# A change to a kernel

A Trainium2 kernel in raw Bass. Each change is traced through the code before it is run; then its result is given, and at the end why.

## The inputs

The reference program's inputs, by name, type and shape:

~~~text
L0_attn_x: float32 [4, 1024, 512]
L0_attn_wq: float32 [512, 512]
L0_attn_wk: float32 [512, 128]
L0_attn_wv: float32 [512, 128]
L0_attn_wo: float32 [512, 512]
L0_attn_gq: float32 [1, 4, 128]
L0_attn_gk: float32 [1, 128]
L0_ffn_gate_w: float32 [32, 512]
L0_ffn_bias: float32 [32]
L0_ffn_w_gate: float32 [32, 256, 512]
L0_ffn_w_up: float32 [32, 256, 512]
L0_ffn_w_down: float32 [32, 512, 256]
L0_ffn_sg: float32 [256, 512]
L0_ffn_su: float32 [256, 512]
L0_ffn_sd: float32 [512, 256]
~~~

## The kernel

This version passes the check below. Parts that the changes do not touch are left out, as marked.

~~~python
from contextlib import ExitStack
import numpy as np
import concourse.bass as bass
from concourse import mybir
F32 = mybir.dt.float32
F32R = mybir.dt.float32r
BF16 = mybir.dt.bfloat16
I32 = mybir.dt.int32
U32 = mybir.dt.uint32
ALU = mybir.AluOpType
ACT = mybir.ActivationFunctionType
AX = mybir.AxisListType
P = 128
B, SEQ, D = 4, 1024, 512
TOK = B * SEQ
NT = TOK // P
KB = D // P
E, TOPK, FF = 32, 6, 256
FB = FF // P
CAP = 192
HALF = CAP // 2
ROUTE_SCALE = 1.5
H, DH = 4, 128
# ... lines 24 to 34 stand in the diff
RING = 9
WGU, WDN = KB * 2 * FF, FB * D
WALL = WGU + WDN
NO_SLOT = 4000.0
SWIGLU_LIMIT = 10.0
LN_EPS, RMS_EPS = 1e-5, 1e-6
def split_products(pe, out, hi_lo_weights, hi_lo_moving, first, last):
    wh, wl = hi_lo_weights
    mh, ml = hi_lo_moving
    pe.matmul(out, wh, mh, start=first, stop=False)
    pe.matmul(out, wh, ml, start=False, stop=False)
    return pe.matmul(out, wl, mh, start=False, stop=last)
# ... lines 47 to 51 left out
def allocate_kept(nc, ctx):
    k = Kept()
    k.ffn_semaphores = []
    def sb(name, shape, dt):
        return ctx.enter_context(nc.sbuf_tensor(name, shape, dt))
# ... lines 57 to 63 left out
    k.shared_hi = sb("shared_hi", [P, WALL], F32R)
    k.shared_lo = sb("shared_lo", [P, WALL], F32R)
    k.router = sb("router", [P, KB, 3, E], F32R)
# ... lines 67 to 71 left out
def setup(nc, a, k, htab, accs):
    with ExitStack() as ctx:
        sb = lambda name, shape, dt: ctx.enter_context(nc.sbuf_tensor(name, shape, dt))
        sem = lambda name: ctx.enter_context(nc.semaphore(name))
# ... lines 76 to 81 left out
        zeros = sb("zeros", [HALF, ROW], F32)
        no_weights = sb("no_weights", [P, KB, E], F32)
        loaded, zeroed, dumps = sem("setup_loaded"), sem("setup_zeroed"), sem("setup_dumps")
        hi_ready = sem("setup_hi")
        with nc.Block() as block:
# ... lines 87 to 100 left out
            def _(pool):
                pool.memset(k.ones_bf[:, :], 1.0)
                pool.memset(no_weights[:, :, :], 0.0)
                pool.memset(k.ln_eps[:, :], LN_EPS)
                pool.memset(k.rms_eps[:, :], RMS_EPS)
                pool.memset(zeros[:, :], 0.0).then_inc(zeroed, 1)
            @block.scalar
            def _(act):
# ... lines 109 to 117 left out
                act.activation(k.wo_hi[:, :, :], raw_wo[:, :, :], ACT.Copy).then_inc(hi_ready, 1)
            @block.vector
            def _(dve):
                dve.wait_ge(hi_ready, 1)
                for lo, raw, hi in ((k.router[:, :, 1, :], raw_router[:, :, :], k.router[:, :, 0, :]),
                                    (k.shared_lo[:, :], raw_shared[:, :], k.shared_hi[:, :]),
# ... lines 124 to 130 stand in the diff
        sem = lambda name: own_semaphore(nc, k, f"{name}{n}")
        x = [sb(f"d_x{u}_", [P, GT, D], F32) for u in range(2)]
        h = [sb(f"d_h{u}_", [P, GT, D], F32) for u in range(2)]
        y = [sb(f"d_y{u}_", [P, GT, D], F32) for u in range(2)]
        stats = sb("d_stats", [P, GT, 6], F32)
# ... lines 136 to 143 stand in the diff
        in_lo = [sb(f"d_in_lo{u}_", [P, FB, GTOK], F32R) for u in range(2)]
        ps_t = [pb(f"d_ps_t{i}_") for i in range(2)]
        ps_gate = [pb(f"d_ps_gate{b}_") for b in range(FB)]
        ps_up = [pb(f"d_ps_up{b}_") for b in range(FB)]
        ps_down = [pb(f"d_ps_down{i}_") for i in range(2)]
        lg_t = sb("d_lg_t", [3 * E, GTOK], F32)
        x_loaded = [[sem(f"d_x_loaded{u}{m}_") for m in range(2)] for u in range(2)]
        h_stored = [sem(f"d_h_stored{u}_") for u in range(2)]
        y_stored = [sem(f"d_y_stored{u}_") for u in range(2)]
        stats_ready, std_ready, h_ready = sem("d_stats_ready"), sem("d_std_ready"), sem("d_h_ready")
        t_ready, t_hi, t_lo = sem("d_t_ready"), sem("d_t_hi"), sem("d_t_lo")
        lg_ready, lg_out, lg_turned, lg_taken = sem("d_lg_ready"), sem("d_lg_out"), sem("d_lg_turned"), sem("d_lg_taken")
        gu_ready, silu_ready, mul_ready = sem("d_gu_ready"), sem("d_silu_ready"), sem("d_mul_ready")
        ihi_ready, ilo_ready = sem("d_ihi_ready"), sem("d_ilo_ready")
        d_ready, y_done = sem("d_d_ready"), sem("d_y_done")
        gu_hi = k.shared_hi[:, 0:WGU].rearrange("p (k c) -> p k c", k=KB)
        gu_lo = k.shared_lo[:, 0:WGU].rearrange("p (k c) -> p k c", k=KB)
# ... lines 161 to 167 stand in the diff
            def _(sp):
                def load(g, u, m):
                    sp.dma_start(x[u][:, 2 * m:2 * m + 2, :], half(src, g, m)).then_inc(x_loaded[u][m], 16)
                for u in range(2):
                    sp.sem_inc(h_stored[u], 16)
                    sp.sem_inc(y_stored[u], 16)
                    for m in range(2):
# ... lines 175 to 198 stand in the diff
                    act.wait_ge(stats_ready, g + 1)
                    act.activation(std[u][:, :], mv[u][:, :, 1], ACT.Sqrt, bias=k.ln_eps[:, :]).then_inc(std_ready, 1)
                def turn(g, u):
                    for c in range(KB):
                        act.wait_ge(t_ready, 4 * g + c + 1)
                        act.activation(ht_hi[u][:, c, :], ps_t[c % 2][:, :], ACT.Copy).then_inc(t_hi, 1)
                    act.wait_ge(lg_ready, g + 1)
                    act.activation(lg_t[:, :], ps_t[0][0:3 * E, :], ACT.Copy).then_inc(lg_out, 1)
                def inner(g, u, b):
                    act.wait_ge(gu_ready, 2 * g + b + 1)
# ... lines 209 to 229 stand in the diff
                dve.sem_inc(mul_ready, 2)
                dve.sem_inc(y_done, 2)
                def take_stats(i, u):
                    for m in range(2):
                        dve.wait_ge(x_loaded[u][m], 16 * i + 16)
# ... lines 235 to 249 left out
                def turn(g, u):
                    for c in range(KB):
                        dve.wait_ge(t_hi, 4 * g + c + 1)
                        dve.tensor_tensor(ht_lo[u][:, c, :], ps_t[c % 2][:, :], ht_hi[u][:, c, :].bitcast(F32),
                                          ALU.subtract).then_inc(t_lo, 1)
                def take_logits(g):
                    dve.wait_ge(lg_turned, g + 1)
                    dve.tensor_scalar(logits[:, bass.ds(g * GT, GT), :],
                                      ps_t[1][:, 0:GT * 3 * E].rearrange("p (j c) -> p j c", j=GT)[:, :, 0:2 * E],
                                      1.0, None, ALU.mult).then_inc(lg_taken, 1)
                def inner(g, u, b):
                    dve.wait_ge(silu_ready, 2 * g + b + 1)
                    dve.tensor_tensor(inter[b][:, :], silu[b][:, :], ps_up[b][:, :], ALU.mult)
                    dve.drain()
                    dve.tensor_scalar(inter[b][:, :], inter[b][:, :], SWIGLU_LIMIT, -SWIGLU_LIMIT,
                                      ALU.min, ALU.max).then_inc(mul_ready, 1)
# ... lines 266 to 278 stand in the diff
                    def add_residual(j):
                        dve.wait_ge(d_ready, 4 * g + j + 1)
# ... lines 281 to 301 stand in the diff
                    pe.wait_ge(t_lo, 4 * g + c + 1)
                    for j in range(GT):
                        got = pe.transpose(ps_t[c % 2][:, j * P:(j + 1) * P], h[u][:, j, c * P:(c + 1) * P],
                                           k.ident[:, :])
                    got.then_inc(t_ready, 1)
                def router(g, u):
                    pe.wait_ge(t_lo, 4 * g + 4 + 2)
# ... lines 309 to 320 left out
                def gate_up(g, u, b):
                    pe.wait_ge(mul_ready, 2 * g + b + 1)
# ... lines 323 to 326 left out
                    got.then_inc(gu_ready, 1)
                def down(g, u, j, b):
                    pe.wait_ge(ilo_ready, 2 * g + b + 1)
                    if b == 0:
                        pe.wait_ge(y_done, 4 * g + j + 1)
                    tok = slice(j * P, (j + 1) * P)
                    got = split_products(pe, ps_down[j % 2][:, :], (in_hi[u][:, b, tok], in_lo[u][:, b, tok]),
# ... lines 334 to 370 stand in the diff
        sem = lambda name: own_semaphore(nc, k, f"{name}{n}")
# ... lines 372 to 406 stand in the diff
        counted, code_done = sem("r_counted"), sem("r_code_d")
        hots, ida, tabbed, tab_done = sem("r_hots"), sem("r_ida"), sem("r_tabbed"), sem("r_tab")
        turned = sem("r_turned")
        flat = lambda t: t[:, :, :].rearrange("p t e -> p (t e)")
        per_token = lambda ap: ap.rearrange("p (t o) -> p t o", o=1).to_broadcast(wide)
# ... lines 412 to 429 stand in the diff
                act.activation(t2[:, :, :], t1[:, :, :], ACT.Abs)
                act.drain()
# ... lines 432 to 475 stand in the diff
                dve.scalar_tensor_tensor(t4[:, :, :], t5[:, :, :], float(TOPK), t3[:, :, :], ALU.is_le, ALU.mult)
                dve.drain()
# ... lines 478 to 491 stand in the diff
                    dve.tensor_copy(by_expert(t2)[:, :, i * NT // 2:(i + 1) * NT // 2],
# ... lines 493 to 498 stand in the diff
                for i in range(2):
                    dve.tensor_tensor(t5[:, i * NT // 2:(i + 1) * NT // 2, :],
                                      ps_cum[i][:, :].rearrange("p (t e) -> p t e", e=E),
                                      by_expert(t4)[:, :, i * NT // 2:(i + 1) * NT // 2].rearrange("p e t -> p t e"),
                                      ALU.add)
                dve.drain()
# ... lines 505 to 538 stand in the diff
                dve.tensor_copy(idx[:, :], ps_cum[0][0:HALF, 0:2 * E])
# ... lines 540 to 548 stand in the diff
                    pe.matmul(ps_cum[i][:, :], k.upto_bf[:, :], cols, start=True, stop=True)
# ... lines 550 to 560 stand in the diff
                with pe.Fori(1, NT // 2 - 1) as i:
                    body(i, 0)
# ... lines 563 to 569 stand in the diff
        sb = lambda name, shape, dt: ctx.enter_context(nc.sbuf_tensor(f"{name}{n}", shape, dt))
        pb = lambda name: ctx.enter_context(nc.psum_tensor(f"{name}{n}", [P, 512], F32))
        sem = lambda name: own_semaphore(nc, k, f"{name}{n}")
        raw = [sb(f"e_raw{u}_", [P, WALL], F32) for u in range(2)]
        w_hi = [sb(f"e_w_hi{u}_", [P, WALL], F32R) for u in range(2)]
# ... lines 575 to 581 left out
        silu = sb("e_silu", [HALF, 2, FF], F32)
        inter = sb("e_inter", [HALF, 2, FF], F32)
        in_hi = sb("e_in_hi", [P, FB * CAP], F32R)
        in_lo = sb("e_in_lo", [P, FB * CAP], F32R)
        y = [[sb(f"e_y{u}{q}_", [HALF, D], F32) for q in range(2)] for u in range(2)]
        ps_t = [pb(f"e_ps_t{i}_") for i in range(2)]
        ps_gu = [pb(f"e_ps_gu{q}_") for q in range(2)]
        ps_in = pb("e_ps_in")
        ps_down = [pb(f"e_ps_down{q}_") for q in range(2)]
# ... lines 591 to 594 left out
        t_ready, t_hi, t_lo, col_done = sem("e_t_ready"), sem("e_t_hi"), sem("e_t_lo"), sem("e_col_done")
        gu_ready, silu_ready, mul_ready = sem("e_gu_ready"), sem("e_silu_ready"), sem("e_mul_ready")
        in_turned, ihi_ready, ilo_ready = sem("e_in_turned"), sem("e_ihi_ready"), sem("e_ilo_ready")
        d_ready, y_ready = sem("e_d_ready"), sem("e_y_ready")
# ... lines 599 to 815 left out
def attention(nc, a, k, src, dst):
    softmax_scale = DH ** -0.5
    HK = H + 1
    half = DH // 2
    with ExitStack() as ctx:
        sb = lambda name, shape, dt: ctx.enter_context(nc.sbuf_tensor(name, shape, dt))
        sem = lambda name: ctx.enter_context(nc.semaphore(name))
# ... lines 823 to 849 left out
        wide = [ctx.enter_context(nc.psum_tensor(f"a_wide{i}", [P, SEQ], F32)) for i in range(2)]
        bank = [ctx.enter_context(nc.psum_tensor(f"a_bank{i}", [P, 512], F32)) for i in range(4)]
        ps_t = [wide[0][:, 0:512], wide[0][:, 512:1024]]
# ... lines 853 to 856 left out
        loaded, seen = sem("a_loaded"), sem("a_seen_by_gpsimd")
        x_loaded = [sem(f"a_x_loaded{u}") for u in range(2)]
        stats_ready, std_ready, h_ready = sem("a_stats"), sem("a_std_ready"), sem("a_h_ready")
        t_ready, t_hi, t_lo = sem("a_t_ready"), sem("a_t_hi"), sem("a_t_lo")
# ... lines 861 to 867 left out
        out_ready, y_done = sem("a_out_ready"), sem("a_y_done")
        r_loaded = [sem(f"a_r_loaded{u}") for u in range(2)]
        y_stored = [sem(f"a_y_stored{u}") for u in range(2)]
# ... lines 871 to 899 left out
                def store(b, s):
                    row = sp.snap(b * SEQ + s * P)
                    sp.wait_ge(y_done, tiles0(b) + s + 1 + 1)
                    sp.dma_start(dst[bass.ds(row, P), :], res[s % 2][:, :]).then_inc(y_stored[s % 2], 16)
# ... lines 904 to 929 left out
                def root(b, j):
                    act.wait_ge(stats_ready, tiles0(b) + j + 1)
                    act.activation(std[j % 2][:, :], mv[j % 2][:, 1:2], ACT.Sqrt, bias=k.ln_eps[:, :]).then_inc(std_ready, 1)
                def turn(b, j):
                    act.wait_ge(t_ready, tiles0(b) + j + 1)
                    act.activation(ht[0][j % 2][:, :, :].rearrange("p k t -> p (k t)"), ps_t[j % 2],
                                   ACT.Copy).then_inc(t_hi, 1)
# ... lines 937 to 1015 left out
                def take_stats(b, j):
                    dve.wait_ge(x_loaded[j % 2], b * 16 * (NQ // 2) + 16 * (j // 2) + 16)
                    dve.bn_stats(stats[j % 2][:, :], x[j % 2][:, :])
# ... lines 1019 to 1023 left out
                def normalise(j):
                    dve.tensor_scalar(h[j % 2][:, :], x[j % 2][:, :], mv[j % 2][:, 0:1], rstd[j % 2][:, :],
                                      ALU.subtract, ALU.mult).then_inc(h_ready, 1)
                def turn(b, j):
                    dve.wait_ge(t_hi, tiles0(b) + j + 1)
                    dve.tensor_tensor(ht[1][j % 2][:, :, :].rearrange("p k t -> p (k t)"), ps_t[j % 2],
                                      ht[0][j % 2][:, :, :].rearrange("p k t -> p (k t)").bitcast(F32),
                                      ALU.subtract).then_inc(t_lo, 1)
# ... lines 1032 to 1092 left out
                def add_residual(b, s):
                    u = s % 2
                    dve.wait_ge(r_loaded[u], b * 16 * (NQ // 2) + 16 * (s // 2) + 16)
                    dve.wait_ge(out_ready, tiles0(b) + s + 1)
                    dve.tensor_tensor(res[u][:, :], ps_y, res[u][:, :], ALU.add).then_inc(y_done, 1)
# ... lines 1098 to 1187 left out
                def turn(b, j):
                    pe.wait_ge(h_ready, tiles0(b) + j + 1)
                    for c in range(KB):
                        got = pe.transpose(ps_t[j % 2][:, c * P:(c + 1) * P], h[j % 2][:, c * P:(c + 1) * P], k.ident[:, :])
                    got.then_inc(t_ready, 1)
# ... lines 1193 to 1292 left out
def build_program(nc, a, out):
    with ExitStack() as ctx:
        k = allocate_kept(nc, ctx)
        htab = nc.dram_tensor("htab", [ROWS, ROW], F32).ap()
        x1 = nc.dram_tensor("x_after_ffn", [ROWS, D], F32).ap()
        x2 = nc.dram_tensor("x_after_attention", [TOK, D], F32).ap()
        slot_dram = nc.dram_tensor("slot_table", [E * CAP], F32).ap()
# ... lines 1300 to 1308 stand in the diff
        ffn(1, x2, out)
def constants():
    tok = np.arange(TOK).reshape(NT, P)
# ... lines 1312 to 1320 stand in the diff
    turn = lambda t: np.ascontiguousarray(t.astype(np.float32).reshape(NQ, P, DH // 2).transpose(1, 0, 2))
    return {
        "ident": np.eye(P, dtype=np.float32),
# ... lines 1324 to 1333 stand in the diff
    }
def laid_out(x, wq, wk, wv, wo, gq, gk, gate_w, bias, w_gate, w_up, w_down, sg, su, sd):
    rows = lambda w, blocks: w.reshape(blocks, P, -1).transpose(1, 0, 2)
    whole = lambda g, u, d: np.concatenate(
        [rows(np.concatenate([g.T, u.T], 1), KB).reshape(P, WGU), rows(d.T, FB).reshape(P, WDN)], 1)
# ... lines 1339 to 1363 left out
    got = run_bass_kernel_spmd(nc, [arrays], core_ids=[0])
    return got.results[0]["out"][0:TOK].reshape(B, SEQ, D)
~~~

## The check

Each version is built for the chip and then run in the instruction-level simulator with its race detector on. The run must end, and the outputs must be finite and agree with the reference within bounds. A version can fail by a data race, a semaphore race, a deadlock, NaN or inf, wrong values, a read of memory that it has not written, or a refusal by the build. The simulator fills memory that was never written with NaN and refuses most reads of bytes that still belong to an earlier tile. The race detector takes semaphore waits and drains, with what follows from them, as order. Queue order serves between TensorE's matmuls and transposes, except in the row-tile case below; on another engine it does not order a compute instruction's write after an earlier compute instruction's read, whatever the distance. It also counts as data races, when nothing orders them, two engines on one PSUM bank and 32-partition quadrant, reads included; two matmuls from different row tiles of one tiling mode into one bank and quadrant; and two Pool instructions in which different Q7 cores both read or both write the same 16 partitions, the cores being counted from each operand's start partition. A wait on an engine's compute instruction covers its earlier compute instructions. Most reads of SBUF or PSUM bytes last written under another tensor's name are refused, padding included.

## Change 1, to the kernel above

~~~diff
--- before.py
+++ after.py
@@ -24,11 +24,14 @@
 GT = 4
 G = NT // GT
 GTOK = GT * P
+GA = 5
+HT_OF = {5: 1, 6: 0, 7: 2}
 SA, SB_ = 12, 16
 ROW = D + E
 DUMP = TOK
 ROWS = TOK + HALF
 EG = 8
+GE = E // EG
 NQ = SEQ // P
 HEADS = NQ * H
 EXP_AHEAD, SCORES_AHEAD = 5, 6
@@ -124,7 +127,7 @@
                                     (k.wqkv_lo[:, :, :], raw_qkv[:, :, :], k.wqkv_hi[:, :, :]),
                                     (k.wo_lo[:, :, :], raw_wo[:, :, :], k.wo_hi[:, :, :])):
                     dve.tensor_tensor(lo, raw, hi.bitcast(F32), ALU.subtract)
-def dense_ffn(nc, k, n, src, acc, htab, logits):
+def dense_ffn(nc, k, n, src, acc, htab, logits, ht_hi, ht_lo):
     with ExitStack() as ctx:
         sb = lambda name, shape, dt: ctx.enter_context(nc.sbuf_tensor(f"{name}{n}", shape, dt))
         pb = lambda name: ctx.enter_context(nc.psum_tensor(f"{name}{n}", [P, 512], F32))
@@ -136,8 +139,6 @@
         mv = [sb(f"d_mv{u}_", [P, GT, 2], F32) for u in range(2)]
         std = [sb(f"d_std{u}_", [P, GT], F32) for u in range(2)]
         rstd = [sb(f"d_rstd{u}_", [P, GT], F32) for u in range(2)]
-        ht_hi = [sb(f"d_ht_hi{u}_", [P, KB, GTOK], F32R) for u in range(2)]
-        ht_lo = [sb(f"d_ht_lo{u}_", [P, KB, GTOK], F32R) for u in range(2)]
         silu = [sb(f"d_silu{b}_", [P, GTOK], F32) for b in range(FB)]
         inter = [sb(f"d_inter{b}_", [P, GTOK], F32) for b in range(FB)]
         in_hi = [sb(f"d_in_hi{u}_", [P, FB, GTOK], F32R) for u in range(2)]
@@ -161,7 +162,7 @@
         dn_hi = k.shared_hi[:, WGU:].rearrange("p (k c) -> p k c", k=FB)
         dn_lo = k.shared_lo[:, WGU:].rearrange("p (k c) -> p k c", k=FB)
         group = lambda ap, g: ap[bass.ds(g * GTOK, GTOK), :].rearrange("(j p) d -> p j d", p=P)
-        last = G // 2 - 1
+        whole = GA // 2
         half = lambda ap, g, m: ap[bass.ds(g * GTOK + m * (GTOK // 2), GTOK // 2), :].rearrange("(j p) d -> p j d", p=P)
         with nc.Block() as block:
             @block.sync
@@ -175,24 +176,27 @@
                         load(u, u, m)
                 sp.wait_ge(h_ready, 1)
                 sp.dma_start(group(htab, 0)[:, :, 0:D], h[0][:, :, :]).then_inc(h_stored[0], 16)
-                def body(i, u, ahead=True, load_next=True):
+                def body(i, u, load_last=False):
                     g = 2 * i + u
-                    if ahead:
-                        sp.wait_ge(h_ready, g + 2)
-                        sp.dma_start(group(htab, g + 1)[:, :, 0:D], h[1 - u][:, :, :]).then_inc(h_stored[1 - u], 16)
+                    sp.wait_ge(h_ready, g + 2)
+                    sp.dma_start(group(htab, g + 1)[:, :, 0:D], h[1 - u][:, :, :]).then_inc(h_stored[1 - u], 16)
+                    if load_last:
+                        load(g + 3, 1 - u, 0)
+                        load(g + 3, 1 - u, 1)
                     for m in range(2):
                         sp.wait_ge(y_done, 4 * g + 2 * m + 2 + 2)
-                        if load_next:
-                            load(g + 2, u, m)
+                        load(g + 2, u, m)
                     sp.dma_start(group(acc, g), y[u][:, :, :]).then_inc(y_stored[u], 16)
-                with sp.Fori(0, last) as i:
+                with sp.Fori(0, whole) as i:
                     body(i, 0)
                     body(i, 1)
-                body(last, 0, load_next=False)
-                body(last, 1, ahead=False, load_next=False)
+                body(whole, 0, load_last=True)
+                for g in range(GA + 1, G):
+                    sp.wait_ge(h_ready, g + 1)
+                    sp.dma_start(group(htab, g)[:, :, 0:D], h[g % 2][:, :, :]).then_inc(h_stored[g % 2], 16)
                 for u in range(2):
                     sp.wait_ge(h_stored[u], 16 * (G // 2 + 1))
-                    sp.wait_ge(y_stored[u], 16 * (G // 2 + 1))
+                    sp.wait_ge(y_stored[u], 16 * ((GA + 1 - u) // 2 + 1))
             @block.scalar
             def _(act):
                 def root(g, u):
@@ -209,21 +213,22 @@
                     act.activation(silu[b][:, :], ps_gate[b][:, :], ACT.Silu).then_inc(silu_ready, 1)
                     act.wait_ge(mul_ready, 2 * g + b + 1 + 2)
                     act.activation(in_hi[u][:, b, :], inter[b][:, :], ACT.Copy).then_inc(ihi_ready, 1)
-                def body(i, u, ahead=True):
+                def body(i, u):
                     g = 2 * i + u
                     inner(g, u, 0)
-                    if ahead:
-                        root(g + 1, 1 - u)
+                    root(g + 1, 1 - u)
                     inner(g, u, 1)
-                    if ahead:
-                        turn(g + 1, 1 - u)
+                    turn(g + 1, 1 - u)
                 root(0, 0)
                 turn(0, 0)
-                with act.Fori(0, last) as i:
+                with act.Fori(0, whole) as i:
                     body(i, 0)
                     body(i, 1)
-                body(last, 0)
-                body(last, 1, ahead=False)
+                body(whole, 0)
+                for g in range(GA + 1, G):
+                    root(g, g % 2)
+                for g in range(GA + 1, G):
+                    turn(g, HT_OF[g])
             @block.vector
             def _(dve):
                 dve.sem_inc(t_lo, 2)
@@ -266,13 +271,11 @@
                     dve.wait_ge(ihi_ready, 2 * g + b + 1)
                     dve.tensor_tensor(in_lo[u][:, b, :], inter[b][:, :], in_hi[u][:, b, :].bitcast(F32),
                                       ALU.subtract).then_inc(ilo_ready, 1)
-                def body(i, u, ahead=True):
+                def body(i, u):
                     g = 2 * i + u
-                    if ahead:
-                        take_stats(i + u, 1 - u)
+                    take_stats(i + u, 1 - u)
                     inner(g, u, 0)
-                    if ahead:
-                        normalise(i + u, 1 - u)
+                    normalise(i + u, 1 - u)
                     take_logits(g)
                     inner(g, u, 1)
                     dve.wait_ge(y_stored[u], 16 * i + 16)
@@ -281,21 +284,26 @@
                         dve.scalar_tensor_tensor(y[u][:, j, :], ps_down[j % 2][:, :], 0.5, x[u][:, j, :],
                                                  ALU.mult, ALU.add).then_inc(y_done, 1)
                     for j in range(GT):
-                        if ahead:
-                            dve.wait_ge(t_hi, 4 * g + 4 + j + 1)
-                            dve.tensor_tensor(ht_lo[1 - u][:, j, :], ps_t[j % 2][:, :],
-                                              ht_hi[1 - u][:, j, :].bitcast(F32), ALU.subtract).then_inc(t_lo, 1)
+                        dve.wait_ge(t_hi, 4 * g + 4 + j + 1)
+                        dve.tensor_tensor(ht_lo[1 - u][:, j, :], ps_t[j % 2][:, :],
+                                          ht_hi[1 - u][:, j, :].bitcast(F32), ALU.subtract).then_inc(t_lo, 1)
                         if j:
                             add_residual(j - 1)
                     add_residual(GT - 1)
                 take_stats(0, 0)
                 normalise(0, 0)
                 turn(0, 0)
-                with dve.Fori(0, last) as i:
+                with dve.Fori(0, whole) as i:
                     body(i, 0)
                     body(i, 1)
-                body(last, 0)
-                body(last, 1, ahead=False)
+                body(whole, 0)
+                for g in range(GA + 1, G):
+                    take_stats(g // 2, g % 2)
+                    normalise(g // 2, g % 2)
+                for g in range(GA + 1, G):
+                    take_logits(g - 1)
+                    turn(g, HT_OF[g])
+                take_logits(G - 1)
             @block.tensor
             def _(pe):
                 def turn(g, u, c):
@@ -334,37 +342,41 @@
                                          (dn_hi[:, b, :], dn_lo[:, b, :]), b == 0, b == FB - 1)
                     if b == FB - 1:
                         got.then_inc(d_ready, 1)
-                def body(i, u, ahead=True):
+                def body(i, u):
                     g = 2 * i + u
                     gate_up(g, u, 0)
                     turn_logits(g)
                     gate_up(g, u, 1)
-                    if ahead:
-                        pe.wait_ge(h_ready, g + 2)
-                        pe.wait_ge(lg_taken, g + 1)
-                        turn(g + 1, 1 - u, 0)
-                        turn(g + 1, 1 - u, 1)
+                    pe.wait_ge(h_ready, g + 2)
+                    pe.wait_ge(lg_taken, g + 1)
+                    turn(g + 1, 1 - u, 0)
+                    turn(g + 1, 1 - u, 1)
                     down(g, u, 0, 0)
                     down(g, u, 1, 0)
                     for j in range(2):
                         down(g, u, j, 1)
-                        if ahead:
-                            turn(g + 1, 1 - u, j + 2)
+                        turn(g + 1, 1 - u, j + 2)
                     for j in range(2, GT):
                         for b in range(FB):
                             down(g, u, j, b)
-                    if ahead:
-                        router(g + 1, 1 - u)
+                    router(g + 1, 1 - u)
                 pe.wait_ge(h_ready, 1)
                 for c in range(KB):
                     turn(0, 0, c)
                 router(0, 0)
-                with pe.Fori(0, last) as i:
+                with pe.Fori(0, whole) as i:
                     body(i, 0)
                     body(i, 1)
-                body(last, 0)
-                body(last, 1, ahead=False)
-def route(nc, a, k, n, htab, logits, slot_dram, slots):
+                body(whole, 0)
+                for g in range(GA + 1, G):
+                    turn_logits(g - 1)
+                    pe.wait_ge(h_ready, g + 1)
+                    pe.wait_ge(lg_taken, g)
+                    for c in range(KB):
+                        turn(g, g % 2, c)
+                    router(g, HT_OF[g])
+                turn_logits(G - 1)
+def route(nc, a, k, n, src, acc, htab, logits, ht_hi, ht_lo, slot_dram, slots):
     with ExitStack() as ctx:
         sb = lambda name, shape, dt: ctx.enter_context(nc.sbuf_tensor(f"{name}{n}", shape, dt))
         pb = lambda name: ctx.enter_context(nc.psum_tensor(f"{name}{n}", [P, 512], F32))
@@ -372,35 +384,51 @@
         wide = [P, NT, E]
         t1, t2, t3, t4, t5 = (sb(f"r_t{i}_", wide, F32) for i in range(1, 6))
         score = sb("r_score", wide, F32)
-        small = sb("r_small", wide, U32)
         seg = sb("r_seg", wide, F32)
         mask = sb("r_mask", wide, F32)
         mask_bf = sb("r_mask_bf", wide, BF16)
         bias = sb("r_bias", [P, E], F32)
         top8 = sb("r_top8", [P, NT, 8], F32)
         per_tok = sb("r_per_tok", [P, NT], F32)
-        code = sb("r_code", wide, I32)
-        code_a = sb("r_code_a", wide, I32)
-        code_b = sb("r_code_b", wide, I32)
-        slot_a = sb("r_slot_a", wide, F32)
-        slot_b = sb("r_slot_b", wide, F32)
-        iota_a = sb("r_iota_a", [P, SA], F32)
-        iota_b = sb("r_iota_b", [P, SB_], F32)
-        tok_id = sb("r_tok_id", [P, NT], F32)
-        diag = sb("r_diag", [EG * SA, EG, SB_], F32)
+        slot_a = sb("r_slot_a", wide, BF16)
+        slot_b = sb("r_slot_b", wide, BF16)
+        raw_a = sb("r_raw_a", [P, SA, E], F32)
+        raw_b = sb("r_raw_b", [P, SB_, E], F32)
+        iota_a = sb("r_iota_a", [P, SA, E], BF16)
+        iota_b = sb("r_iota_b", [P, SB_, E], BF16)
+        part_id = sb("r_part_id", [P, 1], F32)
+        tile_id = sb("r_tile_id", [P, NT], F32)
+        diag = sb("r_diag", [SA * EG, SB_, EG], F32)
         dump = sb("r_dump", [HALF, 1], F32)
-        hot_a = [sb(f"r_hot_a{u}_", [P, E, SA], F32) for u in range(2)]
-        id_a = [sb(f"r_id_a{u}_", [P, E * SA], F32R) for u in range(2)]
-        hot_b = [sb(f"r_hot_b{u}_", [P, E * SB_], F32R) for u in range(2)]
-        picked = sb("r_picked", [EG * SA, E // EG, EG, SB_], F32)
-        table = sb("r_table", [EG * SA, E // EG, SB_], F32)
-        table2 = sb("r_table2", [EG * SA, E // EG, SB_], F32)
+        hot_a = [sb(f"r_hot_a{u}_", [P, GE, SA, EG], BF16) for u in range(2)]
+        part_a = [sb(f"r_part_a{u}_", [P, GE, SA, EG], BF16) for u in range(2)]
+        tile_a = [sb(f"r_tile_a{u}_", [P, GE, SA, EG], BF16) for u in range(2)]
+        hot_b = [sb(f"r_hot_b{u}_", [P, SB_, E], BF16) for u in range(2)]
+        picked = sb("r_picked", [SA * EG, GE, SB_, EG], F32)
+        table = sb("r_table", [SA * EG, GE, SB_], F32)
+        table2 = sb("r_table2", [SA * EG, GE, SB_], F32)
         rows = sb("r_rows", [2 * E, HALF], F32)
         idx = sb("r_idx", [HALF, 2 * E], F32)
         off = sb("r_off", [HALF, 2 * E], F32)
         ps_cum = [pb(f"r_ps_cum{i}_") for i in range(2)]
         ps_tot = [pb(f"r_ps_tot{i}_") for i in range(2)]
-        ps_tab = [pb(f"r_ps_tab{i}_") for i in range(E // EG)]
+        ps_tab = pb("r_ps_tab")
+        xs = [sb(f"r_xs{u}_", [P, GT, D], F32) for u in range(2)]
+        silu, inter = sb("r_silu", [P, GTOK], F32), sb("r_inter", [P, GTOK], F32)
+        in_hi, in_lo = sb("r_in_hi", [P, FB, GTOK], F32R), sb("r_in_lo", [P, FB, GTOK], F32R)
+        ps_gate, ps_up, ps_down = pb("r_ps_gate"), pb("r_ps_up"), pb("r_ps_down")
+        gu_hi = k.shared_hi[:, 0:WGU].rearrange("p (k c) -> p k c", k=KB)
+        gu_lo = k.shared_lo[:, 0:WGU].rearrange("p (k c) -> p k c", k=KB)
+        dn_hi = k.shared_hi[:, WGU:].rearrange("p (k c) -> p k c", k=FB)
+        dn_lo = k.shared_lo[:, WGU:].rearrange("p (k c) -> p k c", k=FB)
+        group = lambda ap, g: ap[g * GTOK:(g + 1) * GTOK, :].rearrange("(j p) d -> p j d", p=P)
+        x_loaded, y_stored = [sem(f"r_x_loaded{u}_") for u in range(2)], [sem(f"r_y_stored{u}_") for u in range(2)]
+        gu_ready, silu_ready, mul_ready = sem("r_gu_ready"), sem("r_silu_ready"), sem("r_mul_ready")
+        ihi_ready, ilo_ready = sem("r_ihi_ready"), sem("r_ilo_ready")
+        d_ready, y_done = sem("r_d_ready"), sem("r_y_done")
+        iotas, seen, idt = sem("r_iotas"), sem("r_seen_by_gpsimd"), sem("r_idt")
+        hotb, zeroed = sem("r_hotb"), sem("r_zeroed")
+        no_slots = sb("r_no_slots", [P, SA * EG], BF16)
         loaded, w_stored, t_stored, t_read = sem("r_loaded"), sem("r_w_stored"), sem("r_t_stored"), sem("r_t_read")
         lg_sum, exp_done, poly, ln_done = sem("r_lg_sum"), sem("r_exp"), sem("r_poly"), sem("r_ln")
         sp_done, score_done, mask_done, w_done = sem("r_sp"), sem("r_score_d"), sem("r_mask_d"), sem("r_w")
@@ -412,18 +440,35 @@
         with nc.Block() as block:
             @block.sync
             def _(sp):
-                for dst, src in ((bias[:, :], a["bias"]), (seg[:, :, :], a["seg"]), (iota_a[:, :], a["iota_a"]),
-                                 (iota_b[:, :], a["iota_b"]), (tok_id[:, :], a["tok_id"]),
+                for dst, from_ in ((bias[:, :], a["bias"]), (seg[:, :, :], a["seg"]), (raw_a[:, :, :], a["iota_a"]),
+                                 (raw_b[:, :, :], a["iota_b"]), (tile_id[:, :], a["tile_id"]), (part_id[:, :], a["part_id"]),
                                  (diag[:, :, :], a["diag"]), (dump[:, :], a["dump"])):
-                    sp.dma_start(dst, src).then_inc(loaded, 16)
+                    sp.dma_start(dst, from_).then_inc(loaded, 16)
+                for g in range(GA, GA + 2):
+                    sp.dma_start(xs[(g - GA) % 2][:, :, :], group(src, g)).then_inc(x_loaded[(g - GA) % 2], 16)
+                def store(g):
+                    sp.wait_ge(y_done, 4 * (g - GA) + 4)
+                    sp.dma_start(group(acc, g), xs[(g - GA) % 2][:, :, :]).then_inc(y_stored[(g - GA) % 2], 16)
+                store(GA)
+                sp.wait_ge(y_stored[0], 16)
+                sp.dma_start(xs[0][:, :, :], group(src, GA + 2)).then_inc(x_loaded[0], 16)
+                store(GA + 1)
                 sp.wait_ge(w_done, 1)
                 with nc.allow_non_contiguous_dma(reason="32 weights behind each row of tokens"):
                     sp.dma_start(htab[0:TOK, D:ROW].rearrange("(t p) e -> p t e", p=P), t1[:, :, :]).then_inc(w_stored, 16)
+                store(GA + 2)
                 sp.wait_ge(tab_done, 1)
-                sp.dma_start(slot_dram.rearrange("(g r b) -> r g b", g=E // EG, b=SB_), table2[:, :, :]).then_inc(t_stored, 16)
+                sp.dma_start(slot_dram.rearrange("(g r b) -> r g b", g=GE, b=SB_), table2[:, :, :]).then_inc(t_stored, 16)
                 sp.wait_ge(t_stored, 16)
-                sp.dma_start(rows[:, :], slot_dram.rearrange("(q s) -> q s", s=HALF)).then_inc(t_read, 16)
+                by_half = slot_dram.rearrange("(g h a e b) -> h g e a b", g=GE, h=2, e=EG, b=SB_)
+                for half in range(2):
+                    for g in range(GE):
+                        at = half * E + g * EG
+                        sp.dma_start(rows[at:at + EG, :].rearrange("e (a b) -> e a b", b=SB_),
+                                     by_half[half, g, :, :, :]).then_inc(t_read, 16)
                 sp.wait_ge(w_stored, 16)
+                sp.wait_ge(y_stored[0], 32)
+                sp.wait_ge(y_stored[1], 16)
             @block.scalar
             def _(act):
                 act.wait_ge(lg_sum, 1)
@@ -432,44 +477,96 @@
                 act.activation(t3[:, :, :], t2[:, :, :], ACT.Exp, scale=-1.0).then_inc(exp_done, 1)
                 act.drain()
                 act.activation(t4[:, :, :], t3[:, :, :], ACT.Ln, bias=1.0).then_inc(ln_done, 1)
+                def inner(g, b):
+                    at = FB * (g - GA) + b
+                    act.wait_ge(gu_ready, at + 1)
+                    act.activation(silu[:, :], ps_gate[:, :], ACT.Silu).then_inc(silu_ready, 1)
+                    act.wait_ge(mul_ready, at + 1)
+                    act.activation(in_hi[:, b, :], inter[:, :], ACT.Copy).then_inc(ihi_ready, 1)
+                act.wait_ge(loaded, 16 * 8)
+                act.activation(iota_a[:, :, :], raw_a[:, :, :], ACT.Copy)
+                act.activation(iota_b[:, :, :], raw_b[:, :, :], ACT.Copy).then_inc(iotas, 1)
+                inner(GA, 0)
                 act.wait_ge(sp_done, 1)
                 act.activation(score[:, :, :], t5[:, :, :], ACT.Sqrt).then_inc(score_done, 1)
-                act.wait_ge(w_done, 1)
+                inner(GA, 1)
+                for g in range(GA + 1, G):
+                    for b in range(FB):
+                        inner(g, b)
                 with act.Fori(0, NT // 2) as i:
                     for u in range(2):
                         act.wait_ge(hots, 2 * i + u + 1)
                         act.wait_ge(tabbed, 2 * i + u + 1)
-                        act.activation(id_a[u][:, :], hot_a[u][:, :, :].rearrange("p e s -> p (e s)"), ACT.Copy,
-                                       scale=tok_id[:, bass.ds(2 * i + u, 1)]).then_inc(ida, 1)
+                        act.activation(tile_a[u][:, :, :, :], hot_a[u][:, :, :, :], ACT.Copy,
+                                       scale=tile_id[:, bass.ds(2 * i + u, 1)]).then_inc(ida, 1)
+            @block.gpsimd
+            def _(pool):
+                pool.memset(no_slots[:, :], 0.0).then_inc(zeroed, 1)
+                for g in range(GA, G):
+                    for b in range(FB):
+                        pool.wait_ge(ihi_ready, FB * (g - GA) + b + 1)
+                        pool.tensor_tensor(in_lo[:, b, :], inter[:, :], in_hi[:, b, :].bitcast(F32),
+                                           ALU.subtract).then_inc(ilo_ready, 1)
+                pool.wait_ge(loaded, 16 * 8)
+                with pool.Fori(0, NT // 2) as i:
+                    for u in range(2):
+                        pool.wait_ge(hots, 2 * i + u + 1)
+                        pool.wait_ge(tabbed, 2 * i + u + 1)
+                        pool.sem_inc(seen, 1)
+                        pool.tensor_scalar(part_a[u][:, :, :, :], hot_a[u][:, :, :, :], part_id[:, :], 1.0,
+                                           ALU.mult, ALU.mult).then_inc(idt, 1)
             @block.vector
             def _(dve):
+                def inner(g, b):
+                    at = FB * (g - GA) + b
+                    dve.wait_ge(silu_ready, at + 1)
+                    if at:
+                        dve.wait_ge(ilo_ready, at)
+                    dve.tensor_tensor(inter[:, :], silu[:, :], ps_up[:, :], ALU.mult)
+                    dve.drain()
+                    dve.tensor_scalar(inter[:, :], inter[:, :], SWIGLU_LIMIT, -SWIGLU_LIMIT,
+                                      ALU.min, ALU.max).then_inc(mul_ready, 1)
+                def add_residual(g, j):
+                    u = (g - GA) % 2
+                    dve.wait_ge(x_loaded[u], 16 * ((g - GA) // 2) + 16)
+                    dve.wait_ge(d_ready, 4 * (g - GA) + j + 1)
+                    dve.scalar_tensor_tensor(xs[u][:, j, :], ps_down[:, :], 0.5, xs[u][:, j, :],
+                                             ALU.mult, ALU.add).then_inc(y_done, 1)
                 dve.tensor_tensor(t1[:, :, :], logits[:, :, 0:E], logits[:, :, E:2 * E], ALU.add).then_inc(lg_sum, 1)
                 dve.wait_ge(exp_done, 1)
                 dve.tensor_scalar(t5[:, :, :], t3[:, :, :], 1.0 / 3.0, -0.5, ALU.mult, ALU.add)
-                dve.tensor_scalar(small[:, :, :], t3[:, :, :], 0.01, None, ALU.is_lt)
+                small = flat(mask).bitcast(U32)
+                dve.tensor_scalar(small, flat(t3), 0.01, None, ALU.is_lt)
                 dve.drain()
                 dve.tensor_tensor(t2[:, :, :], t5[:, :, :], t3[:, :, :], ALU.mult)
                 dve.drain()
                 dve.scalar_tensor_tensor(t5[:, :, :], t2[:, :, :], 1.0, t3[:, :, :], ALU.add, ALU.mult)
                 dve.wait_ge(ln_done, 1)
                 dve.drain()
-                dve.copy_predicated(flat(t4), flat(small), flat(t5))
+                dve.copy_predicated(flat(t4), small, flat(t5))
                 dve.drain()
                 dve.scalar_tensor_tensor(t5[:, :, :], t1[:, :, :], 0.0, t4[:, :, :], ALU.max, ALU.add).then_inc(sp_done, 1)
+                inner(GA, 0)
                 dve.wait_ge(score_done, 1)
-                dve.wait_ge(loaded, 16 * 7)
+                dve.wait_ge(loaded, 16 * 8)
                 dve.tensor_tensor(t1[:, :, :], score[:, :, :],
                                   bias[:, :].rearrange("p (o e) -> p o e", o=1).to_broadcast(wide), ALU.add)
                 dve.drain()
                 for t in range(NT):
                     dve.max(top8[:, t, :], t1[:, t, :])
+                    if t == 3:
+                        inner(GA, 1)
+                    if t % 8 == 7 and t > 8:
+                        add_residual(GA, t // 8 - 1)
                 dve.drain()
                 sixth = top8[:, :, TOPK - 1:TOPK].to_broadcast(wide)
                 dve.tensor_tensor(t2[:, :, :], t1[:, :, :], sixth, ALU.is_gt)
                 dve.tensor_tensor(t3[:, :, :], t1[:, :, :], sixth, ALU.is_equal)
+                add_residual(GA, 3)
                 dve.drain()
                 dve.tensor_reduce(per_tok[:, :], t2[:, :, :], AX.X, ALU.add)
                 dve.tensor_tensor_scan(flat(t4), flat(seg), flat(t3), 0.0, ALU.mult, ALU.add)
+                inner(GA + 1, 0)
                 dve.drain()
                 dve.tensor_tensor(t5[:, :, :], t4[:, :, :], per_token(per_tok[:, :]), ALU.add)
                 dve.drain()
@@ -478,14 +575,18 @@
                 dve.tensor_tensor(mask[:, :, :], t4[:, :, :], t2[:, :, :], ALU.add)
                 dve.drain()
                 dve.tensor_copy(mask_bf[:, :, :], mask[:, :, :]).then_inc(mask_done, 1)
+                inner(GA + 1, 1)
                 dve.tensor_tensor(t1[:, :, :], score[:, :, :], mask[:, :, :], ALU.mult)
                 dve.drain()
                 dve.tensor_reduce(per_tok[:, :], t1[:, :, :], AX.X, ALU.add)
+                add_residual(GA + 1, 0)
                 dve.drain()
                 dve.reciprocal(top8[:, :, 0:1].rearrange("p t o -> p (t o)"), per_tok[:, :])
                 dve.drain()
                 dve.scalar_tensor_tensor(t1[:, :, :], t1[:, :, :], ROUTE_SCALE * 0.5,
                                          top8[:, :, 0:1].to_broadcast(wide), ALU.mult, ALU.mult).then_inc(w_done, 1)
+                for j in range(1, GT):
+                    add_residual(GA + 1, j)
                 dve.wait_ge(counted, 1)
                 by_expert = lambda t: flat(t).rearrange("p (e t) -> p e t", t=NT)
                 for i in range(2):
@@ -493,6 +594,7 @@
                                     ps_tot[i][:, :].rearrange("p (t e) -> p e t", e=E))
                 dve.drain()
                 dve.tensor_tensor_scan(flat(t3), flat(seg), flat(t2), 0.0, ALU.mult, ALU.add)
+                inner(GA + 2, 0)
                 dve.drain()
                 dve.tensor_tensor(t4[:, :, :], t3[:, :, :], t2[:, :, :], ALU.subtract)
                 dve.drain()
@@ -505,34 +607,40 @@
                 dve.scalar_tensor_tensor(t2[:, :, :], t5[:, :, :], float(CAP), mask[:, :, :], ALU.is_le, ALU.mult)
                 dve.drain()
                 dve.scalar_tensor_tensor(t3[:, :, :], t5[:, :, :], -1.0 - NO_SLOT, t2[:, :, :], ALU.add, ALU.mult)
-                dve.drain()
-                dve.tensor_scalar(code[:, :, :], t3[:, :, :], NO_SLOT, None, ALU.add)
-                dve.drain()
-                dve.tensor_scalar(code_a[:, :, :], code[:, :, :], 4, None, ALU.arith_shift_right)
-                dve.tensor_scalar(code_b[:, :, :], code[:, :, :], SB_ - 1, None, ALU.bitwise_and)
-                dve.drain()
-                dve.tensor_copy(slot_a[:, :, :], code_a[:, :, :])
-                dve.tensor_copy(slot_b[:, :, :], code_b[:, :, :])
+                inner(GA + 2, 1)
+                dve.drain()
+                code, code_a, code_b = (flat(t).bitcast(I32) for t in (t2, t4, t5))
+                dve.tensor_scalar(code, flat(t3), NO_SLOT, None, ALU.add)
+                dve.drain()
+                dve.tensor_scalar(code_a, code, 4, None, ALU.arith_shift_right)
+                dve.tensor_scalar(code_b, code, SB_ - 1, None, ALU.bitwise_and)
+                dve.drain()
+                dve.tensor_copy(flat(slot_a), code_a)
+                dve.tensor_copy(flat(slot_b), code_b)
+                add_residual(GA + 2, 0)
+                dve.wait_ge(iotas, 1)
                 dve.drain()
                 with dve.Fori(0, NT // 2) as i:
                     for u in range(2):
                         t = 2 * i + u
                         dve.wait_ge(tabbed, 2 * i + u + 1)
-                        dve.tensor_tensor(hot_b[u][:, :].rearrange("p (e s) -> p e s", e=E),
-                                          slot_b[:, bass.ds(t, 1), :].rearrange("p o e -> p e o").to_broadcast([P, E, SB_]),
-                                          iota_b[:, :].rearrange("p (o s) -> p o s", o=1).to_broadcast([P, E, SB_]),
-                                          ALU.is_equal)
-                        dve.tensor_tensor(hot_a[u][:, :, :],
-                                          slot_a[:, bass.ds(t, 1), :].rearrange("p o e -> p e o").to_broadcast([P, E, SA]),
-                                          iota_a[:, :].rearrange("p (o s) -> p o s", o=1).to_broadcast([P, E, SA]),
+                        dve.tensor_tensor(hot_a[u][:, :, :, :],
+                                          slot_a[:, bass.ds(t, 1), :].rearrange("p o (g e) -> p g o e", g=GE)
+                                          .to_broadcast([P, GE, SA, EG]),
+                                          iota_a[:, :, :].rearrange("p s (g e) -> p g s e", g=GE),
                                           ALU.is_equal).then_inc(hots, 1)
+                        dve.tensor_tensor(hot_b[u][:, :, :], slot_b[:, bass.ds(t, 1), :].to_broadcast([P, SB_, E]),
+                                          iota_b[:, :, :], ALU.is_equal).then_inc(hotb, 1)
+                for j in range(1, GT):
+                    add_residual(GA + 2, j)
                 dve.wait_ge(tabbed, NT + 2)
                 for g in range(E // EG):
-                    dve.tensor_tensor(picked[:, g, :, :], ps_tab[g][0:EG * SA, 0:EG * SB_].rearrange("p (e s) -> p e s", e=EG),
+                    dve.tensor_tensor(picked[:, g, :, :],
+                                      ps_tab[0:SA * EG, g * EG * SB_:(g + 1) * EG * SB_].rearrange("p (s e) -> p s e", e=EG),
                                       diag[:, :, :], ALU.mult)
                 dve.drain()
                 for g in range(E // EG):
-                    dve.tensor_reduce(table[:, g, :], picked[:, g, :, :].rearrange("p e s -> p s e"), AX.X, ALU.add)
+                    dve.tensor_reduce(table[:, g, :], picked[:, g, :, :], AX.X, ALU.add)
                 dve.drain()
                 dve.tensor_scalar(table2[:, :, :], table[:, :, :], float(DUMP), None, ALU.add).then_inc(tab_done, 1)
                 dve.wait_ge(turned, 1)
@@ -540,9 +648,36 @@
                 dve.drain()
                 dve.tensor_scalar(off[:, :], idx[:, :], float(DUMP), dump[:, :], ALU.is_ge, ALU.mult)
                 dve.drain()
-                dve.tensor_tensor(slots[:, :], idx[:, :], off[:, :], ALU.add)
+                in_halves = lambda t: t[:, :].rearrange("s (h e) -> s h e", h=2)
+                dve.tensor_tensor(slots[:, :].rearrange("s (e h) -> s h e", h=2), in_halves(idx), in_halves(off), ALU.add)
             @block.tensor
             def _(pe):
+                pe.wait_ge(zeroed, 1)
+                def gate_up(g, b):
+                    at = FB * (g - GA) + b
+                    if at:
+                        pe.wait_ge(mul_ready, at)
+                    for bank, col in ((ps_gate, b * P), (ps_up, FF + b * P)):
+                        for c in range(KB):
+                            got = split_products(pe, bank[:, :], (gu_hi[:, c, col:col + P], gu_lo[:, c, col:col + P]),
+                                                 (ht_hi[HT_OF[g]][:, c, :], ht_lo[HT_OF[g]][:, c, :]), c == 0, c == KB - 1)
+                    got.then_inc(gu_ready, 1)
+                def down(g, j):
+                    at = 4 * (g - GA) + j
+                    if at:
+                        pe.wait_ge(y_done, at)
+                    pe.wait_ge(ilo_ready, FB * (g - GA) + FB)
+                    tok = slice(j * P, (j + 1) * P)
+                    for b in range(FB):
+                        got = split_products(pe, ps_down[:, :], (in_hi[:, b, tok], in_lo[:, b, tok]),
+                                             (dn_hi[:, b, :], dn_lo[:, b, :]), b == 0, b == FB - 1)
+                    got.then_inc(d_ready, 1)
+                gate_up(GA, 0)
+                gate_up(GA, 1)
+                for j in range(GT):
+                    down(GA, j)
+                gate_up(GA + 1, 0)
+                gate_up(GA + 1, 1)
                 pe.wait_ge(mask_done, 1)
                 for i in range(2):
                     cols = flat(mask_bf)[:, i * 512:(i + 1) * 512]
@@ -550,11 +685,24 @@
                     got = pe.matmul(ps_tot[i][:, :], k.ones_bf[:, :], cols, start=True, stop=True)
                 got.then_inc(counted, 1)
                 pe.sem_inc(tabbed, 2)
+                for j in range(GT):
+                    down(GA + 1, j)
+                gate_up(GA + 2, 0)
+                gate_up(GA + 2, 1)
+                down(GA + 2, 0)
                 def body(i, u, first=False, last=False):
                     pe.wait_ge(ida, 2 * i + u + 1)
-                    for g in range(E // EG):
-                        got = pe.matmul(ps_tab[g][0:EG * SA, 0:EG * SB_], id_a[u][:, g * EG * SA:(g + 1) * EG * SA],
-                                        hot_b[u][:, g * EG * SB_:(g + 1) * EG * SB_], start=first, stop=last)
+                    pe.wait_ge(idt, 2 * i + u + 1)
+                    pe.wait_ge(hotb, 2 * i + u + 1)
+                    if first:
+                        pe.matmul(ps_tab[0:SA * EG, :], no_slots[:, :], hot_b[0][:, :, :].rearrange("p s e -> p (s e)"),
+                                  start=True, stop=False)
+                    for g in range(GE):
+                        of_group = lambda t: t[:, g, :, :].rearrange("p s e -> p (s e)")
+                        b_of_group = hot_b[u][:, :, g * EG:(g + 1) * EG]
+                        out = ps_tab[0:SA * EG, g * EG * SB_:(g + 1) * EG * SB_]
+                        pe.matmul(out, of_group(tile_a[u]), b_of_group, start=False, stop=False)
+                        got = pe.matmul(out, of_group(part_a[u]), b_of_group, start=False, stop=last and g == GE - 1)
                     got.then_inc(tabbed, 1)
                 body(0, 0, first=True)
                 body(0, 1)
@@ -563,7 +711,9 @@
                     body(i, 1)
                 body(NT // 2 - 1, 0)
                 body(NT // 2 - 1, 1, last=True)
-                pe.wait_ge(t_read, 16)
+                for j in range(1, GT):
+                    down(GA + 2, j)
+                pe.wait_ge(t_read, 16 * 2 * GE)
                 pe.transpose(ps_cum[0][0:HALF, 0:2 * E], rows[:, :], k.ident[0:2 * E, 0:2 * E]).then_inc(turned, 1)
 def routed_experts(nc, a, k, n, htab, acc, slots):
     with ExitStack() as ctx:
@@ -1300,9 +1450,13 @@
         setup(nc, a, k, htab, (x1, out))
         def ffn(n, src, acc):
             with nc.sbuf_tensor(f"slots{n}", [HALF, 2 * E], U32) as slots:
-                with nc.sbuf_tensor(f"logits{n}", [P, NT, 2 * E], F32) as logits:
-                    dense_ffn(nc, k, n, src, acc, htab, logits)
-                    route(nc, a, k, n, htab, logits, slot_dram, slots)
+                with ExitStack() as shared:
+                    sb = lambda name, shape, dt: shared.enter_context(nc.sbuf_tensor(f"{name}{n}", shape, dt))
+                    logits = sb("logits", [P, NT, 2 * E], F32)
+                    ht_hi = [sb(f"ht_hi{u}_", [P, KB, GTOK], F32R) for u in range(3)]
+                    ht_lo = [sb(f"ht_lo{u}_", [P, KB, GTOK], F32R) for u in range(3)]
+                    dense_ffn(nc, k, n, src, acc, htab, logits, ht_hi, ht_lo)
+                    route(nc, a, k, n, src, acc, htab, logits, ht_hi, ht_lo, slot_dram, slots)
                 routed_experts(nc, a, k, n, htab, acc, slots)
         ffn(0, a["x"], x1)
         attention(nc, a, k, x1, x2)
@@ -1312,9 +1466,9 @@
     part, col = np.arange(P)[:, None], np.arange(P)[None, :]
     seg = np.ones((P, NT, E), np.float32)
     seg[:, :, 0] = 0.0
-    diag = np.zeros((EG * SA, EG, SB_), np.float32)
-    for g in range(EG):
-        diag[g * SA:(g + 1) * SA, g, :] = 1.0
+    diag = np.zeros((SA, EG, SB_, EG), np.float32)
+    for e in range(EG):
+        diag[:, e, :, e] = 1.0
     dims = np.arange(DH // 2)
     ang = np.power(np.float32(2500.0), (-dims / (DH // 2)).astype(np.float32)).astype(np.float32)
     rad = np.arange(SEQ).astype(np.float32)[:, None] * ang[None, :]
@@ -1324,10 +1478,11 @@
         "causal": np.where(col > part, np.float32(-1e30), np.float32(0)).astype(np.float32),
         "upto": (part <= col).astype(np.float32),
         "seg": seg,
-        "iota_a": np.broadcast_to(np.arange(SA, dtype=np.float32), (P, SA)).copy(),
-        "iota_b": np.broadcast_to(np.arange(SB_, dtype=np.float32), (P, SB_)).copy(),
-        "tok_id": (tok.T - DUMP).astype(np.float32),
-        "diag": diag,
+        "iota_a": np.broadcast_to(np.arange(SA, dtype=np.float32)[:, None], (P, SA, E)).copy(),
+        "iota_b": np.broadcast_to(np.arange(SB_, dtype=np.float32)[:, None], (P, SB_, E)).copy(),
+        "part_id": np.arange(P, dtype=np.float32)[:, None].copy(),
+        "tile_id": np.broadcast_to((tok[:, 0] - DUMP).astype(np.float32), (P, NT)).copy(),
+        "diag": diag.reshape(SA * EG, SB_, EG),
         "dump": np.arange(HALF, dtype=np.float32)[:, None].copy(),
         "cos": turn(np.cos(rad)),
         "sin": np.concatenate([turn(-np.sin(rad)), turn(np.sin(rad))], 2),
~~~

### Trace

1. Hunks in order.
 - Constants: GA=5, HT_OF={5:1,6:0,7:2}, GE=4.
 - `dense_ffn`: `ht_hi`/`ht_lo` become arguments, and its dense blocks stop after group 4. Groups 5 to 7 keep normalise, transpose, router and logits. SP gains `load_last`, and the final `y_stored` counts change.
 - `route`: new xs, silu, inter, in_hi and in_lo. The table operands become BF16, `ps_tab` becomes one bank, and code/small become bitcasts. A Pool block and 16 semaphores are added. The FFN of groups 5 to 7 is interleaved.
 - Slot table: stored as (g a e b), read back by 8 DMAs, and the slots are permuted on write.
 - `build_program`: three ht pairs. Constants: iota, part_id, tile_id and diag are reshaped.

2. Dense SP. `Fori(0, whole)` with whole=2 gives g=0..3, then `body(whole, 0)` is g=4. Loads: 0 and 1 at the start, 2..5 in the loop, then 7 and 6 at g=4. Does `load(g + 3, 1 - u, m)` overwrite x[1] too soon? It holds group 5, whose residual now reads `xs`. The load stands after `sp.wait_ge(h_ready, g + 2)` = 6, which is normalise(5), and that comes later on DVE than the residual of group 3. Closed. `take_stats(3, u)` needs 64 on each `x_loaded[u][m]`: four loads each. Final counts: y_stored[0] 16*(3+1) for groups 0, 2, 4 plus the initial 16; y_stored[1] 16*(2+1) for groups 1, 3. h_stored is 80 on both, since the tail stores 6 and 7. All match.

3. Dense tail, PE against ACT and DVE. PE: turn_logits(5), h_ready 7, lg_taken 6, turn(6), router(6), turn_logits(6), h_ready 8, lg_taken 7, turn(7), router(7), turn_logits(7). ACT: root 6, root 7, turn(6, 0), turn(7, 2). DVE: stats and normalise 6 and 7, take_logits(5), turn(6), take_logits(6), turn(7), take_logits(7). For g=6, c=0 PE waits t_lo 25, and the value is 2+24=26. For c=2 it waits 27, supplied by DVE's turn(6), which follows take_logits(5), whose turn_logits(5) PE has already issued. router(6) waits 30=2+28. No cycle.

4. ht slots. ACT's turn(6) writes ht_hi[0] after t_ready 25. That transpose is issued after gate_up(4) and matmuls complete in program order, so the readers of group 4 are finished. Group 5 stays in ht[1], group 7 goes to fresh ht[2]. In route, `ht_hi[HT_OF[g]]` picks 1, 0, 2, as written. Does h[1] for group 7 overwrite the source of turn(5)? DVE had already passed t_hi 24, which follows those transposes. The h_stored wait inside normalise is in lines left out.

5. Route FFN buffers, at = 0..5. `ps_gate` and `ps_up` are rewritten after mul_ready ≥ at; that DVE instruction follows silu_ready and, behind the drain, the read of ps_up. `inter` is rewritten after `dve.wait_ge(ilo_ready, at)`; Pool increments it only after ihi_ready, so the reads by both ACT and Pool are covered. `silu` is rewritten by ACT after its previous mul_ready wait. in_hi and in_lo for the next group: ACT waits gu_ready 3 (then 5), a matmul issued after all four down() of the previous group. `ps_down` waits y_done ≥ at. All are ordered.

6. Could the interleaving cycle? DVE inner(5,0) follows sp_done, and ACT runs inner(5,0) before waiting sp_done. Residuals (5,0..2) fall at t=15, 23, 31, then (5,3). PE's down(5,3) needs y_done 3, already given. DVE inner(6,1) follows mask_done; PE waits mask_done only after gate_up(6,1), which needs mul_ready 3 from inner(6,0). add_residual(6,0) then needs d_ready 5, behind counted, and mask_done is given. inner(7,*) follows down(6,*), and y_done 8 has been passed. down(7,0) precedes the table loop. down(7,1..3) follows it, and DVE takes them after its own loop. SP's store(GA + 2) waits 12 before tab_done, and DVE increments in that order.

7. xs[0] reload: SP waits y_done 4, stores, waits y_stored[0] 16, loads group 7. DVE waits x_loaded[0] 32. Two increments each, the second issued after the first is observed, so no ambiguous wait. `loaded` has eight DMAs and every wait is 128.

8. Reused bytes. `small` lies in mask; the drain before copy_predicated and the one after separate it from the later mask write. `code` lies in t2, whose last reader is the t3 instruction, followed by inner and a drain. code_a in t4 and code_b in t5 follow further drains. t1, read by the weights DMA, is not rewritten.

9. Table loop, t=0, 1, 2 and 31. tabbed starts at 2. DVE rewrites hot_a[0] for t=2 at tabbed 3, which is PE's body for t=0, itself behind ida, idt and hotb; so the reads by ACT and Pool are finished. The last DVE wait is 34=32+2. Pool's operands all start at partition 0, so core ownership agrees. Pool touches no PSUM.

10. Precision of BF16: 4000>>4=250 and 0..15 are exact, part_id ≤127 exact, tile_id is a multiple of 128 down to -4096 and exact. The sums form in FP32 PSUM.

11. `has_written`. Four column ranges share bank ps_tab. The no_slots matmul, start=True, 96 rows by 512 columns, writes zeros and sets every bit. All later ones use start=False and add. This follows the Trainium skill's PSUM page: only the first matmul in the bank and quadrant clears. `no_slots` is written by Pool before `zeroed`. The output is 2-D [96,128] against moving [128,16,8]: 128 columns each. A shape check of the builder is not visible.

12. Layout. The table row is a*8+e and the column b*8+e'. diag[:, e, :, e] selects the matching expert. DRAM order (g, a, e, b) is 4*96*16=6144 elements. `by_half` has a=6, which fills rows half*32+g*8+e with 6*16=96 values. There are eight DMAs, and `t_read` waits 128. `"s (e h) -> s h e"` restores column 2e+h. Correct.

13. PSUM: 2+2+1+3=8 banks. SBUF in route: about 85,250 bytes, plus 57,600 for logits, ht and slots, which makes about 142,850. The kept tensors are partly left out, so the total cannot be formed; it may lie near 208 KiB. `own_semaphore` is left out too, so the semaphore total is open.

14. DVE operands for hot_a have three free dims, one broadcast with step 0, all in SBUF from partition 0. ACT's tile_a takes a [P,1] scale, a legal form.

15. Forecast: no printed line gives a fault. The riskiest new access is the rewrite of `inter` while Pool still reads it, closed by `dve.wait_ge(ilo_ready, at)`. What remains is a build refusal over space, semaphores or the matmul's shapes. A pass is expected.

Verdict before the run: it passes the check (chance of passing: 73 in 100).

### Result

The version passed the check.

## Why change 1 passed

A near version failed with a data race:

~~~text
RaceCondition: Single-core race (core 0)
READ(r_t2_0) without proper synchronization with prior op WRITE(r_t2_0) which is DVE instruction #246, but this READ is only synchronized with DVE instructions through #245.
Prior Instruction I-1460 : DVE TensorTensor out=[dt.float32@r_t2_0_set:[[1024, 128], [1, 1024]]] in=[dt.float32@r_t1_0_set:[[1024, 128], [1, 1024]], dt.float32@r_top80_set+5:[[256, 128], [8, 32], [0, 32]]] op=AluOpType.is_gt 
Current Instruction I-1465 : DVE TensorReduce out=[dt.float32@r_per_tok0_set:[[32, 128], [1, 32]]] in=[dt.float32@r_t2_0_set:[[1024, 128], [32, 32], [1, 32]]] op=AluOpType.add axis=AxisListType.X 
~~~

From that version to this one:

~~~diff
--- before.py
+++ after.py
@@ -428,5 +428,6 @@
         d_ready, y_done = sem("r_d_ready"), sem("r_y_done")
         iotas, seen, idt = sem("r_iotas"), sem("r_seen_by_gpsimd"), sem("r_idt")
-        hotb = sem("r_hotb")
+        hotb, zeroed = sem("r_hotb"), sem("r_zeroed")
+        no_slots = sb("r_no_slots", [P, SA * EG], BF16)
         loaded, w_stored, t_stored, t_read = sem("r_loaded"), sem("r_w_stored"), sem("r_t_stored"), sem("r_t_read")
         lg_sum, exp_done, poly, ln_done = sem("r_lg_sum"), sem("r_exp"), sem("r_poly"), sem("r_ln")
@@ -501,4 +502,5 @@
             @block.gpsimd
             def _(pool):
+                pool.memset(no_slots[:, :], 0.0).then_inc(zeroed, 1)
                 for g in range(GA, G):
                     for b in range(FB):
@@ -562,7 +564,9 @@
                 dve.tensor_tensor(t3[:, :, :], t1[:, :, :], sixth, ALU.is_equal)
                 add_residual(GA, 3)
+                dve.drain()
                 dve.tensor_reduce(per_tok[:, :], t2[:, :, :], AX.X, ALU.add)
                 dve.tensor_tensor_scan(flat(t4), flat(seg), flat(t3), 0.0, ALU.mult, ALU.add)
                 inner(GA + 1, 0)
+                dve.drain()
                 dve.tensor_tensor(t5[:, :, :], t4[:, :, :], per_token(per_tok[:, :]), ALU.add)
                 dve.drain()
@@ -649,4 +653,5 @@
             @block.tensor
             def _(pe):
+                pe.wait_ge(zeroed, 1)
                 def gate_up(g, b):
                     at = FB * (g - GA) + b
@@ -690,10 +695,13 @@
                     pe.wait_ge(idt, 2 * i + u + 1)
                     pe.wait_ge(hotb, 2 * i + u + 1)
-                    for g in range(E // EG):
+                    if first:
+                        pe.matmul(ps_tab[0:SA * EG, :], no_slots[:, :], hot_b[0][:, :, :].rearrange("p s e -> p (s e)"),
+                                  start=True, stop=False)
+                    for g in range(GE):
                         of_group = lambda t: t[:, g, :, :].rearrange("p s e -> p (s e)")
                         b_of_group = hot_b[u][:, :, g * EG:(g + 1) * EG]
                         out = ps_tab[0:SA * EG, g * EG * SB_:(g + 1) * EG * SB_]
-                        pe.matmul(out, of_group(tile_a[u]), b_of_group, start=first, stop=False)
-                        got = pe.matmul(out, of_group(part_a[u]), b_of_group, start=False, stop=last)
+                        pe.matmul(out, of_group(tile_a[u]), b_of_group, start=False, stop=False)
+                        got = pe.matmul(out, of_group(part_a[u]), b_of_group, start=False, stop=last and g == GE - 1)
                     got.then_inc(tabbed, 1)
                 body(0, 0, first=True)
~~~

The easiest places to break were where FFN work was threaded into the DVE routing chain. `t2` is written by the `ALU.is_gt` instruction and read by `dve.tensor_reduce(per_tok[:, :], t2[:, :, :], AX.X, ALU.add)`. Between them now stand the `is_equal` instruction, `add_residual(GA, 3)` and `dve.drain()`.

The near version kept the residual and lacked that drain. Its message names exactly this pair: the `is_gt` write is DVE instruction #246, and the reduce is ordered only through #245. The rule comes from the message and the stated check: waits and drains order DVE instructions, their place in the queue does not. The Trainium skill's VectorE page also says that the pipeline flush does not make a same-engine read after write safe. The scan's read of `t3` gets its order from the same drain.

A second repair was not what the near run reported. `ps_tab` is one bank holding four column ranges. With `start=first` for each range, each range's first matmul would clear the bits of the earlier ranges, so their next matmuls would overwrite; on the chip, wrong slots are the likely result (not run). Here `no_slots` with `start=True` zeroes and marks all 512 columns once, and every later matmul has `start=False`, as the skill's PSUM page allows.

The trace in hindsight. The forecast was right. Steps 5, 6, 9 and 11 carry the pass: buffer reuse, the interleaving order, the table loop's `tabbed` handshake and the single clearing matmul on `ps_tab`. The reasons have a gap, though. Step 8 checks drains only for the reused bytes, and no step tests the `t2` and `t3` reads behind `add_residual(GA, 3)`, the pair on which the near version failed; step 15 ranks `inter` as riskiest instead. Step 4 left the `h_stored` wait to unseen lines. Step 13 left the SBUF total and the semaphore total open, and step 11 left the matmul's shape check open. The pass settles all of these for the build and the simulator, not for the chip.

To carry over. When work is threaded between a DVE write and its DVE read, check that a drain, or a wait that covers the write, still stands between that pair; an intervening instruction gave no order in this check. When accumulation groups that are open at once are merged into one PSUM bank and quadrant, check that only the first matmul there clears the bits.
